# A change to a kernel

A Trainium2 kernel in raw Bass. Each change is traced through the code before it is run; then its result is given, and at the end why.

## The inputs

From the reference program:

~~~python
kernel_name = 'mk_adaln_d1_jaxref_r8_4522d5'
~~~

The reference program's inputs, by name, type and shape:

~~~text
L0_attn_x: float32 [4, 512, 128]
L0_attn_Wq: float32 [128, 128]
L0_attn_bq: float32 [128]
L0_attn_Wk: float32 [128, 128]
L0_attn_bk: float32 [128]
L0_attn_Wv: float32 [128, 128]
L0_attn_bv: float32 [128]
L0_attn_Wo: float32 [128, 128]
L0_attn_bo: float32 [128]
L0_attn_gamma: float32 [128]
L0_attn_beta: float32 [128]
L0_ffn_gate_w: float32 [128, 8]
L0_ffn_gate_b: float32 [8]
L0_ffn_w1: float32 [8, 128, 512]
L0_ffn_b1: float32 [8, 512]
L0_ffn_w2: float32 [8, 512, 128]
L0_ffn_b2: float32 [8, 128]
L0_ffn_ln_g: float32 [128]
L0_ffn_ln_b: float32 [128]
L0_c: float32 [4, 128]
L0_wmod: float32 [128, 768]
~~~

## The kernel

This version passes the check below. Parts that the changes do not touch are left out, as marked.

~~~python
from contextlib import ExitStack
import concourse.bass as bass
from concourse import mybir
F32 = mybir.dt.float32
F32R = mybir.dt.float32r
ALU = mybir.AluOpType
ACT = mybir.ActivationFunctionType
AX = mybir.AxisListType
P = 128
EPS = 1e-5
TEMP = 0.9
LOWEST = -3.0e38
def ds(i, n=1):
    return bass.ds(i, n)
def build(nc, x, wq, bq, wk, bk, wv, bv, wo, bo, gamma, beta, gate_w, gate_b, w1, b1, w2, b2,
          ln_g, ln_b, c, wmod, out):
    B, T, C = x.shape
    H, DH = 16, C // 16
    E, _, F = w1.shape
    TT = T // P
    NT = B * TT
    QUADS = H // 4
    FC = F // P
    N = B * T
    assert C == P and T == 512 and DH == 8 and FC == 4
# ... lines 26 to 32 stand in the diff
    NFILL = len(FILLS)
    AFTER = []
    for f in range(NFILL):
# ... lines 36 to 38 left out
             [(0, 3, 0), (0, 1, 128), (1, 3, 512), (1, 1, 640)],
             [(2, 3, 0), (2, 1, 128), (3, 3, 512), (3, 1, 640)],
             [(0, 2, 0), (2, 2, 256), (1, 2, 512), (3, 2, 768)]]
# ... lines 42 to 50 stand in the diff
    w1_v = w1.rearrange("e d f -> d e f")
    w2_v = w2.rearrange("e (k f) d -> f e k d", f=P)
    def row(v):
        return v.rearrange("(o n) -> o n", o=1).to_broadcast([P, v.shape[0]])
    with ExitStack() as whole:
        def sem(name):
            return whole.enter_context(nc.semaphore(name))
        def shared(name, shape, dt=F32):
            return whole.enter_context(nc.sbuf_tensor(name, shape, dt))
        xs = shared("xs", [P, NT, C])
        ident = shared("ident", [P, P])
        cols = shared("cols", [P, NROWS])
        half_neg = shared("half_neg", [P, NT])
        gate_out = shared("gate_out", [P, B, C])
        bias_out = shared("bias_out", [P, B, C])
        h2_hi = shared("h2_hi", [P, N], F32R)
        h2_lo = shared("h2_lo", [P, N], F32R)
        logits = shared("logits", [P, NT, E])
        gate_b_all = shared("gate_b_all", [P, E])
        w1_raw = shared("w1_raw", [P, 2, F])
        w2_raw = shared("w2_raw", [P, 2, FC, C])
        b2_rows = shared("b2_rows", [E, C])
        w_in = sem("w_in")
        go = sem("go")
        def wait_apart(eng, sem_, value):
            if not isinstance(value, int):
                value = eng.to_reg(value)
                eng.wait_ge(go, 1)
            eng.wait_ge(sem_, value)
        with ExitStack() as ctx:
# ... lines 81 to 84 left out
            mask = sb("mask", [P, T])
            rows = sb("rows", [NROWS, P])
            wqs, wks, wvs, wos = (sb(n, [P, C]) for n in ("wqs", "wks", "wvs", "wos"))
            gws = sb("gws", [P, E])
            wmods = sb("wmods", [P, 6 * C])
            bv_all, bo_all, gam_all, bet_all, lng_all, lnb_all = (
                sb(n, [P, C]) for n in ("bv_all", "bo_all", "gam_all", "bet_all", "lng_all", "lnb_all"))
# ... lines 92 to 95 left out
            gate_mid = sb("gate_mid", [P, B, C])
            bias_mid = sb("bias_mid", [P, B, C])
# ... lines 98 to 101 left out
            norm = sb("norm", [P, TT, C])
            hT = sb("hT", [P, T])
            q_out = sb("q_out", [P, 2, T], F32R)
            k_out = sb("k_out", [P, 2, T], F32R)
            v_all = sb("v_all", [P, B, TT, C])
            v_pad = sb("v_pad", [P, TT, H, 32])
            qa = sb("qa", [P, 2, 2, T], F32R)
            ka = sb("ka", [P, 2, 2, T], F32R)
            qb = sb("qb", [P, QUADS, 2, T], F32R)
            kb = sb("kb", [P, QUADS, 2, T], F32R)
            junk = sb("junk", [P, 2, T])
            maxes = sb("maxes", [P, H * TT])
            max_out = sb("max_out", [4 * TT, QUADS, 2, P], F32R)
# ... lines 115 to 120 stand in the diff
            ys = sb("ys", [P, TT, C])
            h2 = sb("h2", [P, T])
            S = ps("S", [P, 2, 1024])
            X = ps("X", [P, 2, 512])
# ... lines 125 to 131 stand in the diff
            mod_ps, gmid_ps, gout_ps, modc_set, clamped, modrow_set = map(sem, ("mod_ps", "gmid_ps", "gout_ps", "modc_set", "clamped", "modrow_set"))
            x_stat, x_aggr, x_var, x_rstd, x_norm = map(sem, ("x_stat", "x_aggr", "x_var", "x_rstd", "x_norm"))
            xT_ps, hT_set, q_ps, k_ps, v_ps = map(sem, ("xT_ps", "hT_set", "q_ps", "k_ps", "v_ps"))
            q_hi, q_lo, k_hi, k_lo, v_set, qk_saved = map(sem, ("q_hi", "q_lo", "k_hi", "k_lo", "v_set", "qk_saved"))
            a_in = [sem(f"a_in{s}") for s in range(2)]
            b_in = [sem(f"b_in{q}") for q in range(QUADS)]
            fill_ps, rowmax, maxT_ps, max_hi, max_lo, max_saved = map(sem, ("fill_ps", "rowmax", "maxT_ps", "max_hi", "max_lo", "max_saved"))
            vpad_set, unit_ps, exps, masked, pv_ps, o_out = map(sem, ("vpad_set", "unit_ps", "exps", "masked", "pv_ps", "o_out"))
            oT1_ps, rec_set, onorm_set, oT2_ps, oT_set, y_ps, y_set = map(sem, ("oT1_ps", "rec_set", "onorm_set", "oT2_ps", "oT_set", "y_ps", "y_set"))
# ... lines 141 to 156 stand in the diff
                for dst, src in ((bv_all, bv), (gam_all, gamma), (bet_all, beta), (lng_all, ln_g), (lnb_all, ln_b)):
                    sp.dma_start(dst[:], row(src)).then_inc(bcast_in, 16)
                for dst, src in ((bo_all, row(bo)), (gate_b_all, row(gate_b)), (wos, wo), (gws, gate_w), (b2_rows, b2)):
# ... lines 160 to 214 stand in the diff
                                   pattern=[[-1, P]], channel_multiplier=1).then_inc(ident_set, 1)
                pool.memset(half_neg[:], -0.5).then_inc(consts_set, 1)
                pool.memset(mask[:], 0.0).then_inc(consts_set, 1)
                pool.wait_ge(consts_set, 2)
# ... lines 219 to 224 stand in the diff
                    pool.wait_ge(var, b + 1)
                    pool.tensor_tensor(rstd[:], vare[:], half_neg[:, 0:TT], ALU.pow).then_inc(done, 1)
                with pool.Fori(0, B) as b:
                    inv_sqrt(x_var, x_rstd, b)
# ... lines 229 to 235 stand in the diff
                            elif u < 4:
                                v = probs[:, q % 2, ds(u * 1024, 1024)].rearrange("p (h c) -> p h c", h=2)[:, :, 0:2 * P]
                                pattern = [[0, 2], [0, 2], [1, P]]
                            else:
                                v = probs[:, q % 2, ds(u * 1024, 1024)].rearrange("p (h c) -> p h c", h=4)[:, :, 0:P]
# ... lines 241 to 243 left out
                def finish(b):
                    pool.tensor_tensor(xs[:, ds(TT * b, TT), :], xs[:, ds(TT * b, TT), :],
                                       bias_mid[:, ds(b), :].to_broadcast([P, TT, C]), ALU.add).then_inc(xb_set, 1)
# ... lines 247 to 253 stand in the diff
                attend(B - 1)
# ... lines 255 to 260 stand in the diff
                pe.wait_ge(sil_step, 4)
                pe.wait_ge(mod_in, 16)
                for n, j in enumerate((0, 1, 3, 4)):
                    mm = pe.matmul(O[:, n * B:(n + 1) * B], wmods[:, j * C:(j + 1) * C], silu[:], start=True, stop=True)
                mm.then_inc(mod_ps, 1)
                for j, bank, done in ((2, 0, gmid_ps), (5, 1, gout_ps)):
                    for b in range(B):
                        mm = pe.matmul(S[:, 0, ds(bank * 512 + b * C, C)], silu_wide[:, b, :], wmods[:, j * C:(j + 1) * C],
                                       start=True, stop=True)
                    mm.then_inc(done, 1)
                pe.wait_ge(proj_in, 48)
# ... lines 272 to 294 stand in the diff
                    for head, tile, col in FILLS[f]:
                        pair, rows_ = head // 2, slice(64 * (head % 2), 64 * (head % 2) + 64)
                        mm = pe.matmul(X[:, f % 2, col:col + P * (tile + 1)], qa[rows_, q % 2, pair, tile * P:(tile + 1) * P],
                                       ka[rows_, q % 2, pair, 0:P * (tile + 1)], start=True, stop=True, skip_group_check=True)
                    mm.then_inc(fill_ps, 1)
                def max_turn(b, q):
# ... lines 301 to 313 stand in the diff
                        mm = pe.matmul(S[:, slot, col:col + T - P * ch], kb[rows_, q, head // 2, ch * P:(ch + 1) * P],
                                       qb[rows_, q, head // 2, ch * P:T], start=True, stop=True, skip_group_check=True)
                    mm.then_inc(unit_ps, 1)
                def values(b, q, n):
                    ch, unit = PV_ORDER[n]
# ... lines 319 to 326 stand in the diff
                        mm = pe.matmul(O[32 * j:32 * j + 32, ch * P:T], v_pad[:, ch, 4 * q + j, :],
                                       probs[:, q % 2, at:at + T - P * ch], start=(n == 0), stop=(n == TT - 1),
                                       tile_position=(0, 32 * j), skip_group_check=True)
                    if n == TT - 1:
                        mm.then_inc(pv_ps, 1)
                def attend(b, nxt):
                    for q in range(QUADS):
                        for s in range(NFILL):
                            if s % 2 == 0:
                                scores(b, q, s // 2)
                            if nxt is not None:
                                rowmax_fill(nxt, q, s)
                                if s == 1 and q >= 1:
                                    max_turn(nxt, q - 1)
                            if s % 2 == 1 and s < 9 and q >= 1:
                                values(b, q - 1, s // 2)
                    if nxt is not None:
                        max_turn(nxt, QUADS - 1)
# ... lines 345 to 351 stand in the diff
                        bank = (M, O)[t % 2]
                        if t >= 2:
                            pe.wait_ge(onorm_set, TT * b + t - 1)
                        for q in range(QUADS):
                            mm = pe.transpose(bank[:, q * P:(q + 1) * P], o_spread[:, q, t * P:(t + 1) * P], ident[:])
                        mm.then_inc(oT1_ps, 1)
# ... lines 358 to 360 left out
                    mm.then_inc(oT2_ps, 1)
                    pe.wait_ge(oT_set, b + 1)
                    for t in range(TT):
                        mm = pe.matmul(O[:, t * C:(t + 1) * C], oT[:, t * P:(t + 1) * P], wos[:], start=True, stop=True)
                    mm.then_inc(y_ps, 1)
                    for t in range(TT):
# ... lines 367 to 379 stand in the diff
                for q in range(QUADS):
                    for f in range(NFILL):
                        rowmax_fill(0, q, f)
                    max_turn(0, q)
                with pe.Fori(0, B - 1) as b:
                    attend(b, b + 1)
                    finish(b, b + 1)
                attend(B - 1, None)
# ... lines 388 to 419 stand in the diff
                                           ACT.Exp, scale=SCALE).then_inc(exps, 1)
                        if q >= 1:
# ... lines 422 to 434 stand in the diff
                    finish(b)
                attend(B - 1)
# ... lines 437 to 442 stand in the diff
                dve.tensor_scalar(sil[:, 1, :], sil[:, 0, :], 1.0, None, ALU.add).then_inc(sil_step, 1)
                dve.wait_ge(sil_step, 1)
# ... lines 445 to 452 left out
                dve.tensor_scalar(modc[:, 1:4:2, :], mods[:, 1:4:2, :], 1.0, None, ALU.add).then_inc(modc_set, 1)
                def layer_stats(src, stat, aggr, var, b):
                    for t in range(TT):
                        dve.bn_stats(stats[:, t, :], src(t)).then_inc(stat, 1)
                    for t in range(TT):
                        wait_apart(dve, stat, TT * b + t + 1)
                        dve.bn_aggr(mv[:, t, :], stats[:, t, :]).then_inc(aggr, 1)
                    dve.wait_ge(aggr, TT * b + TT)
                    dve.tensor_scalar(vare[:], mv[:, :, 1], EPS, None, ALU.add).then_inc(var, 1)
                def normalise(src, dst, rs, done, b):
                    dve.wait_ge(rs, b + 1)
# ... lines 464 to 494 stand in the diff
                    g = S[:, 0, bank * 512:bank * 512 + 512].rearrange("p (b c) -> p b c", c=C)
                    dve.wait_ge(done, 1)
# ... lines 497 to 499 left out
                    dve.tensor_scalar(sign, twice, -1.0, None, ALU.add).then_inc(clamped, 1)
                    dve.scalar_tensor_tensor(out=size, in0=twice, scalar=-1.0, in1=g, op0=ALU.add, op1=ALU.mult).then_inc(clamped, 1)
# ... lines 502 to 504 left out
                    dve.tensor_tensor(g_dst[:], signed, wt[:].unsqueeze(1).to_broadcast([P, B, C]), ALU.mult).then_inc(modrow_set, 1)
                    dve.tensor_tensor(b_dst[:], signed, bs[:].unsqueeze(1).to_broadcast([P, B, C]), ALU.mult).then_inc(modrow_set, 1)
                def max_fill(b, q, f):
                    wait_apart(dve, fill_ps, NFILL * (QUADS * b + q) + f + 1)
                    k = AFTER[f] - len(FILLS[f])
                    for n, (head, tile, col) in enumerate(FILLS[f]):
                        if not (isinstance(b, int) and b == 0 and q == 0 and k + n < 2):
                            wait_apart(dve, rowmax, NMAX * (QUADS * b + q) + k + n - 1)
                        width = P * (tile + 1)
                        at = TT * (4 * q + head) + tile
                        dve.tensor_tensor_reduce(out=junk[:, (k + n) % 2, 0:width], in0=X[:, f % 2, col:col + width],
                                                 in1=mask[:, T - width:T], scale=1.0, scalar=LOWEST, op0=ALU.add,
# ... lines 517 to 523 stand in the diff
                    dve.scalar_tensor_tensor(out=max_out[:, q, 1, :], in0=turned, scalar=-1.0, in1=max_out[:, q, 0, :].bitcast(F32),
                                             op0=ALU.mult, op1=ALU.subtract).then_inc(max_lo, 1)
                def row_maxima(b):
                    for q in range(QUADS):
                        for f in range(NFILL):
                            max_fill(b, q, f)
                            if f == 1 and q >= 1:
                                max_split(b, q - 1)
# ... lines 532 to 545 stand in the diff
                    layer_stats(lambda t: ys[:, t, :], y_stat, y_aggr, y_var, b)
                    normalise(lambda t: ys[:, t, :], norm, y_rstd, y_norm, b)
                    dve.wait_ge(y_norm, TT * b + TT)
                    dve.tensor_tensor(ys[:], norm[:], gate_mid[:, ds(b), :].to_broadcast([P, TT, C]), ALU.mult).then_inc(y_gated, 1)
                    dve.wait_ge(y_gated, b + 1)
                    dve.wait_ge(xb_set, b + 1)
# ... lines 552 to 568 stand in the diff
                dve.wait_ge(modrow_set, 4)
                dve.wait_ge(late_in, 80)
                row_maxima(0)
                with dve.Fori(0, B - 1) as b:
# ... lines 573 to 575 left out
        with ExitStack() as ctx:
            def sb(name, shape, dt=F32):
                return ctx.enter_context(nc.sbuf_tensor(name, shape, dt))
            def ps(name, shape):
# ... lines 580 to 586 stand in the diff
            w2_hi = sb("w2_hi", [P, 2, FC, C], F32R)
            w2_lo = sb("w2_lo", [P, 2, FC, C], F32R)
            act_full = sb("act_full", [P, 2, HALF])
            act_hi = sb("act_hi", [P, SLOTS, HALF], F32R)
            act_lo = sb("act_lo", [P, SLOTS, HALF], F32R)
            gate_row = sb("gate_row", [P, 2, N])
            gated = sb("gated", [P, 2, HALF])
            acc = sb("acc", [P, N])
            order = sb("order", [P, E])
            top = sb("top", [P, 8, NT])
            pick = sb("pick", [P, 9, NT, E])
            gates = sb("gates", [P, NT, E])
            gatesT = sb("gatesT", [E, N])
# ... lines 600 to 603 left out
            outs = sb("outs", [P, 2, TT, C])
            H1 = ps("H1", [P, 2, HALF])
            Y = ps("Y", [P, 2, HALF])
            order_set, step, masked_exp, gates_set = map(sem, ("order_set", "step", "masked_exp", "gates_set"))
            gT_ps, gT_set, bias_ps, acc_init, gates_saved = map(sem, ("gT_ps", "gT_set", "bias_ps", "acc_init", "gates_saved"))
            row_in = [sem(f"row_in{s}") for s in range(2)]
            w_hi, w_lo = sem("w_hi"), sem("w_lo")
            h_ps, gelu_full, gelu_hi, lo_set = map(sem, ("h_ps", "gelu_full", "gelu_hi", "lo_set"))
            mm2, y_done, gate_done, acc_done = map(sem, ("mm2", "y_done", "gate_done", "acc_done"))
            xo_set, outT_ps, f_stat, f_aggr, f_var, f_rstd, f_norm, f_gated, f_out, stored = map(
                sem, ("xo_set", "outT_ps", "f_stat", "f_aggr", "f_var", "f_rstd", "f_norm", "f_gated", "f_out", "stored"))
            block = ctx.enter_context(nc.Block())
            @block.sync
            def _(sp):
# ... lines 618 to 620 left out
                def load_row(e, slot):
                    sp.dma_start(gate_row[:, slot, :], gates_dram[ds(e)].to_broadcast([P, N])).then_inc(row_in[slot], 16)
                for slot in range(2):
                    load_row(slot, slot)
                with sp.Fori(0, E // 2 - 1) as i:
                    sp.wait_ge(w_lo, 4 * i + 4)
                    sp.dma_start(w1_raw[:], w1_v[:, ds(2 * i + 2, 2), :]).then_inc(w_in, 16)
                    sp.dma_start(w2_raw[:], w2_v[:, ds(2 * i + 2, 2), :, :]).then_inc(w_in, 16)
                    for slot in range(2):
                        sp.wait_ge(gate_done, 4 * i + 2 * slot + 2)
                        load_row(2 * i + 2 + slot, slot)
# ... lines 632 to 636 left out
            def _(pool):
                for e in range(E):
                    pool.memset(order[:, e:e + 1], float(E - e)).then_inc(order_set, 1)
                for b in range(B):
# ... lines 641 to 652 stand in the diff
            @block.tensor
            def _(pe):
                def first(i, u):
                    e, half, k = u // UE, u // FC % 2, u % FC
                    if u % UE == 0:
                        pe.wait_ge(w_lo, 4 * i + 2 * e + 2)
                    if isinstance(i, int) and i == 0:
# ... lines 660 to 663 left out
                    for tb in range(2):
                        cols_ = slice(half * HALF + tb * 512, half * HALF + (tb + 1) * 512)
                        for n, (w, h) in enumerate(((w1_hi, h2_hi), (w1_hi, h2_lo), (w1_lo, h2_hi))):
# ... lines 667 to 669 left out
                def second(i, u):
                    e, half, k = u // UE, u // FC % 2, u % FC
                    pe.wait_ge(lo_set, 2 * UE * i + u + 1)
                    if k == 0:
                        done = 2 * e + half - 1
                        if not (isinstance(i, int) and 4 * i + done <= 0):
                            pe.wait_ge(gate_done, 4 * i + done)
                    for tb in range(2):
                        for n, (w, h) in enumerate(((w2_hi, act_hi), (w2_hi, act_lo), (w2_lo, act_hi))):
                            mm = pe.matmul(Y[:, half, tb * 512:(tb + 1) * 512], w[:, e, k, :],
# ... lines 680 to 682 left out
                for u in range(LAG):
                    first(0, u)
                pe.wait_ge(gates_set, 1)
                for t in range(NT):
                    mm = pe.transpose(Y[0:E, t // 8, (t % 8) * P:(t % 8 + 1) * P], gates[:, t, :], ident[:])
# ... lines 688 to 694 left out
                for u in range(2 * UE):
                    second(0, u)
                    first(u // (2 * UE) if u + LAG < 2 * UE else 1, (u + LAG) % (2 * UE))
                with pe.Fori(1, E // 2 - 1) as i:
                    for u in range(2 * UE):
                        second(i, u)
                        first(i if u + LAG < 2 * UE else i + 1, (u + LAG) % (2 * UE))
                last = E // 2 - 1
                for u in range(2 * UE):
                    second(last, u)
                    if u + LAG < 2 * UE:
                        first(last, u + LAG)
                for b in range(B):
                    pe.wait_ge(acc_done, 2 * E - 1 + b // 2)
                    if b == 0:
                        pe.wait_ge(gate_done, 2 * E)
                    for t in range(TT):
                        mm = pe.transpose(Y[:, b // 2, (b % 2) * 512 + t * P:(b % 2) * 512 + (t + 1) * P],
                                          acc[:, (b * TT + t) * P:(b * TT + t + 1) * P], ident[:])
                    mm.then_inc(outT_ps, 1)
            @block.scalar
            def _(act):
                act.wait_ge(masked_exp, 1)
                act.activation(pick[:, 7], pick[:, 6], ACT.Exp).then_inc(masked_exp, 1)
                def gelu(i, u):
                    e, half, k = u // UE, u // FC % 2, u % FC
                    n = 2 * UE * i + u
                    bias = cols[:, ds(2 * FC * i + FC * e + k)]
                    wait_apart(act, h_ps, n + 1)
                    if not (isinstance(i, int) and n < 2):
# ... lines 725 to 735 left out
            def _(dve):
# ... lines 737 to 764 left out
                dve.wait_ge(order_set, E)
# ... lines 766 to 779 left out
                for n in range(4):
                    dve.tensor_copy(gatesT[:, n * 512:(n + 1) * 512], Y[0:E, n // 2, (n % 2) * 512:(n % 2 + 1) * 512]).then_inc(gT_set, 1)
                for n in range(4):
                    dve.wait_ge(bias_ps, n + 1)
                    dve.tensor_copy(acc[:, n * 512:(n + 1) * 512], Y[:, n // 2, (n % 2) * 512:(n % 2 + 1) * 512]).then_inc(acc_init, 1)
# ... lines 785 to 792 left out
                def gate(i, g):
                    e, half = g // 2, g % 2
# ... lines 795 to 797 left out
                    if not (isinstance(i, int) and i == 0 and e == 0):
                        dve.wait_ge(acc_done, 4 * i + g - 1)
                    dve.tensor_tensor(gated[:, half, :], Y[:, half, :], gate_row[:, e, half * HALF:(half + 1) * HALF],
                                      ALU.mult).then_inc(gate_done, 1)
# ... lines 802 to 819 left out
                for b in range(B):
# ... lines 821 to 828 left out
                    dve.tensor_scalar(vare[:], mv[:, :, 1], EPS, None, ALU.add).then_inc(f_var, 1)
# ... lines 830 to 837 left out
                    dve.tensor_tensor(o, o, gate_out[:, b:b + 1, :].to_broadcast([P, TT, C]), ALU.mult).then_inc(f_gated, 1)
                    dve.wait_ge(f_gated, b + 1)
                    dve.wait_ge(xo_set, b + 1)
                    dve.tensor_tensor(o, o, xs[:, b * TT:(b + 1) * TT, :], ALU.add).then_inc(f_out, 1)
# ... lines 842 to 859 left out
~~~

## The check

Each version is built for the chip and then run in the instruction-level simulator with its race detector on. The run must end, and the outputs must be finite and agree with the reference within bounds. A version can fail by a data race, a semaphore race, a deadlock, NaN or inf, wrong values, a read of memory that it has not written, or a refusal by the build. The simulator fills memory that was never written with NaN and refuses most reads of bytes that still belong to an earlier tile.

## Change 1, to the kernel above

~~~diff
--- before.py
+++ after.py
@@ -26,7 +26,9 @@
     SCALE = float(DH) ** -0.5
     ROW_BQ, ROW_BK, ROW_C, NROWS = E * FC, E * FC + 1, E * FC + 2, E * FC + 2 + B
     Q_PIECE, K_PIECE = (0, 0, 1), (0, 1, 0)
-    MAX_ROW = 32
+    MAX_ROW = 3 * DH
+    ROWS = MAX_ROW + 2
+    ONE = 1
     FILLS = [[(0, 3, 0)], [(1, 3, 0)], [(0, 2, 0), (0, 0, 384)], [(1, 2, 0), (1, 0, 384)],
              [(2, 3, 0)], [(3, 3, 0)], [(2, 2, 0), (2, 0, 384)], [(3, 2, 0), (3, 0, 384)],
              [(0, 1, 0), (2, 1, 256)], [(1, 1, 0), (3, 1, 256)]]
@@ -42,9 +44,8 @@
     NU = len(UNITS)
     PLACE = {(h, ch): u * 1024 + col for u, parts in enumerate(UNITS) for h, ch, col in parts}
     PV_ORDER = [(0, 1), (1, 3), (3, 3), (2, 4)]
-    q_halves = nc.dram_tensor("q_halves", [B, 2, C, T], F32)
-    k_halves = nc.dram_tensor("k_halves", [B, 2, C, T], F32)
-    max_halves = nc.dram_tensor("max_halves", [B, 2, H, T], F32)
+    q_rows = nc.dram_tensor("q_rows", [B, H, ROWS, T], F32)
+    k_rows = nc.dram_tensor("k_rows", [B, H, ROWS, T], F32)
     gates_dram = nc.dram_tensor("gates_dram", [E, N], F32)
     x_v = x.rearrange("b (t p) c -> p (b t) c", p=P)
     out_v = out.rearrange("b (t p) c -> p (b t) c", p=P)
@@ -115,6 +116,7 @@
             probs = sb("probs", [P, 2, NU * 1024])
             clamp = probs[:, 0, 0:8 * B * C].rearrange("p (n b c) -> p n b c", b=B, c=C)
             o_spread = sb("o_spread", [P, QUADS, T])
+            ones = junk[0:B * H]
             rec = sb("rec", [P, TT, H])
             o_norm = sb("o_norm", [P, TT, C])
             oT = sb("oT", [P, T])
@@ -125,7 +127,7 @@
             O = ps("O", [P, 512])
             M = ps("M", [P, 512])
             rows_in, mod_in, proj_in, bcast_in, late_in = map(sem, ("rows_in", "mod_in", "proj_in", "bcast_in", "late_in"))
-            x_in = sem("x_in")
+            x_in, ones_saved = sem("x_in"), sem("ones_saved")
             ident_set, consts_set, zero_set = map(sem, ("ident_set", "consts_set", "zero_set"))
             cols_ps, cols_set = sem("cols_ps"), sem("cols_set")
             sil_exp, sil_step = sem("sil_exp"), sem("sil_step")
@@ -141,16 +143,19 @@
             y_stat, y_aggr, y_var, y_rstd, y_norm, y_gated, xb_set, x1_set = map(sem, ("y_stat", "y_aggr", "y_var", "y_rstd", "y_norm", "y_gated", "xb_set", "x1_set"))
             r_stat, r_aggr, r_var, r_rstd, r_norm, rT_ps = map(sem, ("r_stat", "r_aggr", "r_var", "r_rstd", "r_norm", "rT_ps"))
             h2hi_set, h2_set, h2lo_set, lg_ps, lg_set = map(sem, ("h2hi_set", "h2_set", "h2lo_set", "lg_ps", "lg_set"))
+            from_one = (x_in, hT_set, q_lo, k_lo, v_set, v_ps, qk_saved, x_norm, xT_ps,
+                        exps, h2hi_set, h2_set, lg_set, o_out, oT1_ps, pv_ps, y_ps, oT2_ps, lg_ps, max_saved)
             block = ctx.enter_context(nc.Block())
             @block.sync
             def _(sp):
+                sp.wait_ge(go, 1)
                 sp.dma_start(rows[0:E * FC, :], b1.rearrange("e (k f) -> (e k) f", f=P)).then_inc(rows_in, 16)
                 sp.dma_start(rows[ROW_BQ:ROW_BQ + 1, :], bq.rearrange("(o n) -> o n", o=1)).then_inc(rows_in, 16)
                 sp.dma_start(rows[ROW_BK:ROW_BK + 1, :], bk.rearrange("(o n) -> o n", o=1)).then_inc(rows_in, 16)
                 sp.dma_start(rows[ROW_C:NROWS, :], c).then_inc(rows_in, 16)
                 sp.dma_start(wmods[:], wmod).then_inc(mod_in, 16)
                 with sp.Fori(0, B) as b:
-                    sp.wait_ge(x_in, 16 * b)
+                    sp.wait_ge(x_in, ONE + 16 * b)
                     sp.dma_start(xs[:, ds(TT * b, TT), :], x_v[:, ds(TT * b, TT), :]).then_inc(x_in, 16)
                 for dst, src in ((wqs, wq), (wks, wk), (wvs, wv)):
                     sp.dma_start(dst[:], src).then_inc(proj_in, 16)
@@ -160,55 +165,54 @@
                     sp.dma_start(dst[:], src).then_inc(late_in, 16)
                 sp.dma_start(w1_raw[:], w1_v[:, 0:2, :]).then_inc(w_in, 16)
                 sp.dma_start(w2_raw[:], w2_v[:, 0:2, :, :]).then_inc(w_in, 16)
+                sp.wait_ge(zero_set, 5)
+                sp.dma_start(k_rows[:, :, MAX_ROW:ROWS, :].rearrange("b h r t -> (b h) (r t)"),
+                             ones[:].rearrange("p r t -> p (r t)")).then_inc(ones_saved, 16)
                 with sp.Fori(0, B) as b:
-                    sp.wait_ge(q_lo, b + 1)
-                    sp.dma_start(q_halves[ds(b)].rearrange("o s c t -> c (o s) t"), q_out[:].bitcast(F32)).then_inc(qk_saved, 16)
-                    sp.wait_ge(k_lo, b + 1)
-                    sp.dma_start(k_halves[ds(b)].rearrange("o s c t -> c (o s) t"), k_out[:].bitcast(F32)).then_inc(qk_saved, 16)
+                    for done, src, dst, piece in ((q_lo, q_out, q_rows, Q_PIECE), (k_lo, k_out, k_rows, K_PIECE)):
+                        sp.wait_ge(done, ONE + b + 1)
+                        rows_of = dst[ds(b)].rearrange("o h r t -> (o h) r t")
+                        for r, half in enumerate(piece):
+                            sp.dma_start(rows_of[:, DH * r:DH * (r + 1), :], src[:, half, :].bitcast(F32)).then_inc(qk_saved, 16)
                 def load_a(b, q):
-                    slot = q % 2
-                    if q >= 2:
-                        sp.wait_ge(b_in[q - 2], 96 * (b + 1))
-                    elif not (isinstance(b, int) and b == 0):
-                        sp.wait_ge(b_in[q + 2], 96 * b)
-                    for dst, src, piece in ((qa, q_halves, Q_PIECE), (ka, k_halves, K_PIECE)):
+                    if not (isinstance(b, int) and b == 0 and q < 2):
+                        sp.wait_ge(maxT_ps, QUADS * b + q - 1)
+                    for dst, src in ((qa, q_rows), (ka, k_rows)):
+                        heads = src[ds(b)].rearrange("o (g par) r t -> (o par) r g t", par=2)
                         for par in range(2):
-                            heads = src[ds(b)].rearrange("o s (g par i) t -> (o s) par i g t", par=2, i=DH)
-                            for r, half in enumerate(piece):
-                                at = 64 * par + DH * r
-                                sp.dma_start(dst[at:at + DH, slot, :, :].bitcast(F32),
-                                             heads[half, par, :, 2 * q:2 * q + 2, :]).then_inc(a_in[slot], 16)
-                def to_b(b, q):
-                    slot = q % 2
-                    sp.wait_ge(max_lo, QUADS * b + q + 1)
-                    sp.dma_start(max_halves[ds(b)].rearrange("o s h (t p) -> (h t) (o s) p", p=P)[4 * TT * q:4 * TT * (q + 1)],
-                                 max_out[:, q, :, :].bitcast(F32)).then_inc(max_saved, 16)
-                    sp.wait_ge(max_saved, 16 * (QUADS * b + q + 1))
+                            sp.dma_start(dst[64 * par:64 * par + MAX_ROW, q % 2].bitcast(F32),
+                                         heads[par, 0:MAX_ROW, 2 * q:2 * q + 2, :]).then_inc(a_in[q % 2], 16)
+                def load_b(b, q):
                     if not (isinstance(b, int) and b == 0):
                         sp.wait_ge(unit_ps, NU * (QUADS * (b - 1) + q + 1))
-                    for par in range(2):
-                        at = 64 * par + MAX_ROW
-                        rows_of = max_halves[ds(b)].rearrange("o s (g par) t -> (o s) par g t", par=2)
-                        sp.dma_start(qb[at:at + 2, q, :, :].bitcast(F32), rows_of[:, par, 2 * q:2 * q + 2, :]).then_inc(b_in[q], 16)
-                    for dst, src in ((qb, qa), (kb, ka)):
+                    for dst, src in ((kb, k_rows), (qb, q_rows)):
+                        heads = src[ds(b)].rearrange("o (g par) r t -> (o par) r g t", par=2)
+                        if dst is qb:
+                            sp.wait_ge(max_lo, QUADS * b + q + 1)
+                            for half in range(2):
+                                sp.dma_start(src[ds(b), 4 * q:4 * q + 4, MAX_ROW + half].rearrange("o h (t p) -> (o h) t p", p=P),
+                                             max_out[:, q, half, :].bitcast(F32)).then_inc(max_saved, 16)
+                            sp.wait_ge(max_saved, ONE + 32 * (QUADS * b + q + 1))
                         for par in range(2):
-                            at = 64 * par
-                            sp.dma_start(dst[at:at + 3 * DH, q, :, :].bitcast(F32),
-                                         src[at:at + 3 * DH, slot, :, :].bitcast(F32)).then_inc(b_in[q], 16)
+                            sp.dma_start(dst[64 * par:64 * par + ROWS, q].bitcast(F32),
+                                         heads[par, :, 2 * q:2 * q + 2, :]).then_inc(b_in[q], 16)
                 def stage(b):
+                    load_a(b, 0)
+                    load_a(b, 1)
                     for q in range(QUADS):
-                        load_a(b, q)
-                        if q >= 1:
-                            to_b(b, q - 1)
-                    to_b(b, QUADS - 1)
-                sp.wait_ge(qk_saved, 32 * B)
-                sp.wait_ge(zero_set, 6)
+                        load_b(b, q)
+                        if q + 2 < QUADS:
+                            load_a(b, q + 2)
+                sp.wait_ge(ones_saved, 16)
+                sp.wait_ge(qk_saved, ONE + 96 * B)
                 stage(0)
                 with sp.Fori(0, B - 1) as b:
                     stage(b + 1)
             @block.gpsimd
             def _(pool):
                 pool.memset(ident[:], 0.0).then_inc(ident_set, 1)
+                for s_ in from_one:
+                    pool.sem_inc(s_, ONE)
                 pool.sem_inc(go, 1)
                 pool.wait_ge(ident_set, 1)
                 pool.affine_select(out=ident[:], in_=ident[:], compare_op=ALU.not_equal, fill=1.0, base=0,
@@ -219,6 +223,8 @@
                 pool.affine_select(out=mask[:, T - P:T], in_=mask[:, T - P:T], compare_op=ALU.is_ge, fill=LOWEST, base=0,
                                    pattern=[[-1, P]], channel_multiplier=1).then_inc(consts_set, 1)
                 pool.memset(v_pad[:], 0.0).then_inc(consts_set, 1)
+                pool.memset(kb[:].bitcast(F32), 0.0).then_inc(zero_set, 1)
+                pool.memset(qb[:].bitcast(F32), 0.0).then_inc(zero_set, 1)
                 pool.wait_ge(consts_set, 4)
                 pool.memset(v_pad[:, :, :, DH:DH + 1], 1.0).then_inc(consts_set, 1)
                 def inv_sqrt(var, done, b):
@@ -229,7 +235,7 @@
                 def attend(b):
                     for q in range(QUADS):
                         for u in range(NU):
-                            wait_apart(pool, exps, NU * (QUADS * b + q) + u + 1)
+                            wait_apart(pool, exps, ONE + NU * (QUADS * b + q) + u + 1)
                             if u < 2:
                                 v = probs[:, q % 2, ds(u * 1024, 1024)].rearrange("p (h c) -> p h c", h=2)[:, :, 0:P]
                                 pattern = [[0, 2], [1, P]]
@@ -247,7 +253,7 @@
                     inv_sqrt(y_var, y_rstd, b)
                     inv_sqrt(r_var, r_rstd, b)
                 pool.wait_ge(modrow_set, 4)
-                pool.wait_ge(x_norm, NT)
+                pool.wait_ge(x_norm, ONE + NT)
                 with pool.Fori(0, B - 1) as b:
                     attend(b)
                     finish(b)
@@ -255,6 +261,7 @@
                 finish(B - 1)
             @block.tensor
             def _(pe):
+                pe.wait_ge(go, 1)
                 pe.wait_ge(ident_set, 2)
                 pe.wait_ge(rows_in, 64)
                 pe.transpose(M[:, 0:NROWS], rows[:], ident[0:NROWS, 0:NROWS]).then_inc(cols_ps, 1)
@@ -272,23 +279,23 @@
                 pe.wait_ge(cols_set, 1)
                 pe.wait_ge(modc_set, 2)
                 with pe.Fori(0, B) as b:
-                    pe.wait_ge(x_norm, TT * b + TT)
-                    pe.wait_ge(hT_set, b)
+                    pe.wait_ge(x_norm, ONE + TT * b + TT)
+                    pe.wait_ge(hT_set, ONE + b)
                     for t in range(TT):
                         mm = pe.transpose(M[:, t * P:(t + 1) * P], norm[:, t, :], ident[:])
                     mm.then_inc(xT_ps, 1)
-                    pe.wait_ge(hT_set, b + 1)
-                    pe.wait_ge(q_lo, b)
+                    pe.wait_ge(hT_set, ONE + b + 1)
+                    pe.wait_ge(q_lo, ONE + b)
                     pe.matmul(O[:], wqs[:], hT[:], start=True, stop=True).then_inc(q_ps, 1)
-                    pe.wait_ge(k_lo, b)
+                    pe.wait_ge(k_lo, ONE + b)
                     pe.matmul(X[:, 0, :], wks[:], hT[:], start=True, stop=True).then_inc(k_ps, 1)
-                    pe.wait_ge(v_set, b)
+                    pe.wait_ge(v_set, ONE + b)
                     for t in range(TT):
                         mm = pe.matmul(X[:, 1, t * C:(t + 1) * C], hT[:, t * P:(t + 1) * P], wvs[:], start=True, stop=True)
                     mm.then_inc(v_ps, 1)
                 def rowmax_fill(b, q, f):
                     if f == 0:
-                        pe.wait_ge(a_in[q % 2], 192 * (2 * b + q // 2 + 1))
+                        pe.wait_ge(a_in[q % 2], 64 * (2 * b + q // 2 + 1))
                     if not (isinstance(b, int) and b == 0 and q == 0 and f < 2):
                         before = AFTER[f - 2] if f >= 2 else AFTER[f - 2] - NMAX
                         pe.wait_ge(rowmax, NMAX * (QUADS * b + q) + before)
@@ -301,13 +308,13 @@
                     pe.wait_ge(rowmax, NMAX * (QUADS * b + q + 1))
                     pe.wait_ge(max_lo, QUADS * b + q)
                     if q == 0 and not (isinstance(b, int) and b == 0):
-                        pe.wait_ge(h2hi_set, b - 1)
-                        pe.wait_ge(h2_set, b - 1)
+                        pe.wait_ge(h2hi_set, ONE + b - 1)
+                        pe.wait_ge(h2_set, ONE + b - 1)
                     pe.transpose(M[0:4 * TT, 0:P], maxes[:, 4 * TT * q:4 * TT * (q + 1)], ident[:]).then_inc(maxT_ps, 1)
                 def scores(b, q, u):
                     if u == 0:
-                        pe.wait_ge(b_in[q], 96 * (b + 1))
-                    pe.wait_ge(exps, NU * QUADS * b + max(NU * q + u - 1, 0))
+                        pe.wait_ge(b_in[q], 64 * (b + 1))
+                    pe.wait_ge(exps, ONE + NU * QUADS * b + max(NU * q + u - 1, 0))
                     slot = (NU * q + u) % 2
                     for head, ch, col in UNITS[u]:
                         rows_ = slice(64 * (head % 2), 64 * (head % 2) + 64)
@@ -319,8 +326,8 @@
                     if n == 0:
                         if q == 0:
                             pe.wait_ge(vpad_set, b + 1)
-                            pe.wait_ge(lg_set, b)
-                        pe.wait_ge(o_out, QUADS * b + q)
+                            pe.wait_ge(lg_set, ONE + b)
+                        pe.wait_ge(o_out, ONE + QUADS * b + q)
                     pe.wait_ge(masked, NU * (QUADS * b + q) + unit + 1)
                     for j in range(4):
                         at = PLACE[j, ch]
@@ -345,7 +352,7 @@
                     for n in range(TT):
                         values(b, QUADS - 1, n)
                 def finish(b, nxt):
-                    pe.wait_ge(o_out, QUADS * b + QUADS)
+                    pe.wait_ge(o_out, ONE + QUADS * b + QUADS)
                     if nxt is not None:
                         pe.wait_ge(max_lo, QUADS * nxt + QUADS)
                     for t in range(TT):
@@ -367,13 +374,13 @@
                         pe.wait_ge(r_norm, TT * b + t + 1)
                         mm = pe.transpose(M[:, t * P:(t + 1) * P], norm[:, t, :], ident[:])
                     mm.then_inc(rT_ps, 1)
-                    pe.wait_ge(h2_set, b + 1)
+                    pe.wait_ge(h2_set, ONE + b + 1)
                     for t in range(TT):
                         mm = pe.matmul(O[:, t * E:(t + 1) * E], h2[:, t * P:(t + 1) * P], gws[:], start=True, stop=True)
                     mm.then_inc(lg_ps, 1)
-                pe.wait_ge(q_lo, B)
-                pe.wait_ge(k_lo, B)
-                pe.wait_ge(v_set, B)
+                pe.wait_ge(q_lo, ONE + B)
+                pe.wait_ge(k_lo, ONE + B)
+                pe.wait_ge(v_set, ONE + B)
                 pe.wait_ge(clamped, 8)
                 pe.wait_ge(consts_set, 5)
                 pe.wait_ge(late_in, 80)
@@ -388,32 +395,33 @@
                 finish(B - 1, None)
             @block.scalar
             def _(act):
+                act.wait_ge(go, 1)
                 act.wait_ge(cols_ps, 1)
                 act.activation(cols[:], M[:, 0:NROWS], ACT.Copy).then_inc(cols_set, 1)
                 act.wait_ge(cols_set, 1)
                 act.activation(sil[:, 0, :], cols[:, ROW_C:ROW_C + B], ACT.Exp, scale=-1.0).then_inc(sil_exp, 1)
                 with act.Fori(0, B) as b:
                     act.wait_ge(modc_set, 2)
-                    wait_apart(act, xT_ps, b + 1)
-                    wait_apart(act, v_ps, b)
+                    wait_apart(act, xT_ps, ONE + b + 1)
+                    wait_apart(act, v_ps, ONE + b)
                     act.activation(hT[:], M[:], ACT.Identity, scale=modc[:, 1, ds(b)], bias=modc[:, 0, ds(b)]).then_inc(hT_set, 1)
-                    act.wait_ge(qk_saved, 32 * b)
+                    act.wait_ge(qk_saved, ONE + 32 * b)
                     act.wait_ge(q_ps, b + 1)
                     act.activation(q_out[:, 0, :], O[:], ACT.Identity, bias=cols[:, ROW_BQ:ROW_BQ + 1]).then_inc(q_hi, 1)
                     act.wait_ge(k_ps, b + 1)
                     act.activation(k_out[:, 0, :], X[:, 0, :], ACT.Identity, bias=cols[:, ROW_BK:ROW_BK + 1]).then_inc(k_hi, 1)
                 def o_copy(b, q):
-                    act.wait_ge(pv_ps, QUADS * b + q + 1)
+                    act.wait_ge(pv_ps, ONE + QUADS * b + q + 1)
                     if q == 0:
-                        act.wait_ge(oT1_ps, TT * b)
+                        act.wait_ge(oT1_ps, ONE + TT * b)
                     act.activation(o_spread[:, q, :], O[:], ACT.Copy).then_inc(o_out, 1)
                 def attend(b):
-                    wait_apart(act, pv_ps, QUADS * b)
+                    wait_apart(act, pv_ps, ONE + QUADS * b)
                     act.activation(v_pad[:, :, :, 0:DH], v_all[:, ds(b), :, :].rearrange("p o t (h i) -> p (o t) h i", i=DH),
                                    ACT.Copy).then_inc(vpad_set, 1)
                     for q in range(QUADS):
                         if q >= 2:
-                            act.wait_ge(pv_ps, QUADS * b + q - 1)
+                            act.wait_ge(pv_ps, ONE + QUADS * b + q - 1)
                         for u in range(NU):
                             act.wait_ge(unit_ps, NU * (QUADS * b + q) + u + 1)
                             act.activation(probs[:, q % 2, u * 1024:(u + 1) * 1024], S[:, (NU * q + u) % 2, :],
@@ -422,13 +430,13 @@
                             o_copy(b, q - 1)
                     o_copy(b, QUADS - 1)
                 def finish(b):
-                    act.wait_ge(oT2_ps, b + 1)
-                    act.wait_ge(y_ps, b)
+                    act.wait_ge(oT2_ps, ONE + b + 1)
+                    act.wait_ge(y_ps, ONE + b)
                     act.activation(oT[:], M[:], ACT.Copy).then_inc(oT_set, 1)
                     wait_apart(act, rT_ps, b + 1)
                     act.activation(h2_hi[:, ds(T * b, T)], M[:], ACT.Identity, scale=modc[:, 3, ds(b)],
                                    bias=modc[:, 2, ds(b)]).then_inc(h2hi_set, 1)
-                act.wait_ge(v_set, B)
+                act.wait_ge(v_set, ONE + B)
                 act.wait_ge(consts_set, 5)
                 with act.Fori(0, B - 1) as b:
                     attend(b)
@@ -437,6 +445,8 @@
                 finish(B - 1)
             @block.vector
             def _(dve):
+                dve.wait_ge(go, 1)
+                dve.memset(ones, 1.0).then_inc(zero_set, 1)
                 dve.memset(qa[:].bitcast(F32), 0.0).then_inc(zero_set, 1)
                 dve.memset(ka[:].bitcast(F32), 0.0).then_inc(zero_set, 1)
                 dve.wait_ge(sil_exp, 1)
@@ -464,31 +474,32 @@
                     for t in range(TT):
                         dve.tensor_scalar(dst[:, t, :], src(t), mv[:, t, 0:1], rstd[:, t:t + 1],
                                           ALU.subtract, ALU.mult).then_inc(done, 1)
-                with dve.Fori(0, B) as b:
-                    def tile_of_x(t):
-                        return xs[:, ds(TT * b + t), :].rearrange("p o c -> p (o c)")
-                    dve.wait_ge(x_in, 16 * b + 16)
-                    wait_apart(dve, x_norm, TT * b)
-                    layer_stats(tile_of_x, x_stat, x_aggr, x_var, b)
-                    dve.wait_ge(xT_ps, b)
-                    normalise(tile_of_x, norm, x_rstd, x_norm, b)
+                def tile_of_x(b):
+                    return lambda t: xs[:, ds(TT * b + t), :].rearrange("p o c -> p (o c)")
+                def x_stats(b):
+                    dve.wait_ge(x_in, ONE + 16 * b + 16)
+                    wait_apart(dve, x_norm, ONE + TT * b)
+                    layer_stats(tile_of_x(b), x_stat, x_aggr, x_var, b)
+                def project(b, nxt):
+                    dve.wait_ge(xT_ps, ONE + b)
+                    normalise(tile_of_x(b), norm, x_rstd, x_norm, b)
+                    if nxt is not None:
+                        x_stats(nxt)
                     dve.wait_ge(q_hi, b + 1)
                     dve.scalar_tensor_tensor(out=q_out[:, 1, :], in0=O[:], scalar=cols[:, ROW_BQ:ROW_BQ + 1],
                                              in1=q_out[:, 0, :].bitcast(F32), op0=ALU.add, op1=ALU.subtract).then_inc(q_lo, 1)
                     dve.wait_ge(k_hi, b + 1)
                     dve.scalar_tensor_tensor(out=k_out[:, 1, :], in0=X[:, 0, :], scalar=cols[:, ROW_BK:ROW_BK + 1],
                                              in1=k_out[:, 0, :].bitcast(F32), op0=ALU.add, op1=ALU.subtract).then_inc(k_lo, 1)
-                    dve.wait_ge(v_ps, b + 1)
+                    dve.wait_ge(v_ps, ONE + b + 1)
                     dve.wait_ge(bcast_in, 80)
                     dve.tensor_tensor(v_all[:, ds(b), :, :].rearrange("p o t c -> p (o t) c"),
                                       X[:, 1, :].rearrange("p (t c) -> p t c", c=C),
                                       bv_all[:].unsqueeze(1).to_broadcast([P, TT, C]), ALU.add).then_inc(v_set, 1)
-                dve.memset(qb[:].bitcast(F32), 0.0).then_inc(zero_set, 1)
-                dve.memset(kb[:].bitcast(F32), 0.0).then_inc(zero_set, 1)
-                dve.wait_ge(zero_set, 4)
-                for par in range(2):
-                    at = 64 * par + MAX_ROW
-                    dve.memset(kb[at:at + 2].bitcast(F32), 1.0).then_inc(zero_set, 1)
+                x_stats(0)
+                with dve.Fori(0, B - 1) as b:
+                    project(b, b + 1)
+                project(B - 1, None)
                 for n, (done, bank, wt, bs, g_dst, b_dst) in enumerate((
                         (gmid_ps, 0, gam_all, bet_all, gate_mid, bias_mid),
                         (gout_ps, 1, lng_all, lnb_all, gate_out, bias_out))):
@@ -517,7 +528,7 @@
                                                  op1=ALU.max, accum_out=maxes[:, at:at + 1]).then_inc(rowmax, 1)
                 def max_split(b, q):
                     dve.wait_ge(maxT_ps, QUADS * b + q + 1)
-                    dve.wait_ge(max_saved, 16 * QUADS * b)
+                    dve.wait_ge(max_saved, ONE + 32 * QUADS * b)
                     turned = M[0:4 * TT, 0:P]
                     dve.tensor_scalar(max_out[:, q, 0, :], turned, -1.0, None, ALU.mult).then_inc(max_hi, 1)
                     dve.wait_ge(max_hi, QUADS * b + q + 1)
@@ -532,14 +543,14 @@
                     max_split(b, QUADS - 1)
                 def finish(b):
                     for t in range(TT):
-                        dve.wait_ge(oT1_ps, TT * b + t + 1)
+                        dve.wait_ge(oT1_ps, ONE + TT * b + t + 1)
                         o = (M, O)[t % 2][:].rearrange("p (h i) -> p h i", i=32)
                         dve.reciprocal(rec[:, t, :], o[:, :, DH]).then_inc(rec_set, 1)
                         dve.wait_ge(rec_set, TT * b + t + 1)
-                        dve.wait_ge(oT2_ps, b)
+                        dve.wait_ge(oT2_ps, ONE + b)
                         dve.tensor_tensor(o_norm[:, t, :].rearrange("p (h i) -> p h i", i=DH), o[:, :, 0:DH],
                                           rec[:, t, :].unsqueeze(2).to_broadcast([P, H, DH]), ALU.mult).then_inc(onorm_set, 1)
-                    dve.wait_ge(y_ps, b + 1)
+                    dve.wait_ge(y_ps, ONE + b + 1)
                     dve.tensor_tensor(ys[:], O[:].rearrange("p (t c) -> p t c", c=C),
                                       bo_all[:].unsqueeze(1).to_broadcast([P, TT, C]), ALU.add).then_inc(y_set, 1)
                     wait_apart(dve, y_set, b + 1)
@@ -552,17 +563,15 @@
                     x1 = xs[:, ds(TT * b, TT), :]
                     dve.tensor_tensor(x1, x1, ys[:], ALU.add).then_inc(x1_set, 1)
                     wait_apart(dve, x1_set, b + 1)
-                    def tile_of_x(t):
-                        return xs[:, ds(TT * b + t), :].rearrange("p o c -> p (o c)")
-                    layer_stats(tile_of_x, r_stat, r_aggr, r_var, b)
-                    normalise(tile_of_x, norm, r_rstd, r_norm, b)
+                    layer_stats(tile_of_x(b), r_stat, r_aggr, r_var, b)
+                    normalise(tile_of_x(b), norm, r_rstd, r_norm, b)
                     dve.wait_ge(rT_ps, b + 1)
-                    dve.wait_ge(h2hi_set, b + 1)
-                    dve.wait_ge(lg_ps, b)
+                    dve.wait_ge(h2hi_set, ONE + b + 1)
+                    dve.wait_ge(lg_ps, ONE + b)
                     dve.tensor_scalar(h2[:], M[:], modc[:, 3, ds(b)], modc[:, 2, ds(b)], ALU.mult, ALU.add).then_inc(h2_set, 1)
-                    dve.wait_ge(h2_set, b + 1)
+                    dve.wait_ge(h2_set, ONE + b + 1)
                     dve.tensor_tensor(h2_lo[:, ds(T * b, T)], h2[:], h2_hi[:, ds(T * b, T)].bitcast(F32), ALU.subtract).then_inc(h2lo_set, 1)
-                    dve.wait_ge(lg_ps, b + 1)
+                    dve.wait_ge(lg_ps, ONE + b + 1)
                     dve.tensor_tensor(logits[:, ds(TT * b, TT), :], O[:, 0:TT * E].rearrange("p (t e) -> p t e", e=E),
                                       gate_b_all[:].unsqueeze(1).to_broadcast([P, TT, E]), ALU.add).then_inc(lg_set, 1)
                 dve.wait_ge(consts_set, 3)
@@ -580,7 +589,7 @@
                 return ctx.enter_context(nc.psum_tensor(name, shape, F32))
             HALF = N // 2
             UE = 2 * FC
-            LAG = 2
+            LAG = 3
             SLOTS = 4
             w1_hi = sb("w1_hi", [P, 2, F], F32R)
             w1_lo = sb("w1_lo", [P, 2, F], F32R)
@@ -641,12 +650,17 @@
                     v = xs[:, b * TT:(b + 1) * TT, :]
                     pool.tensor_tensor(v, v, bias_out[:, b:b + 1, :].to_broadcast([P, TT, C]), ALU.add).then_inc(xo_set, 1)
                 pool.wait_ge(acc_init, 4)
-                with pool.Fori(0, E) as e:
-                    for half in range(2):
-                        pool.wait_ge(gate_done, 2 * e + half + 1)
-                        a = acc[:, half * HALF:(half + 1) * HALF]
-                        pool.wait_ge(acc_done, 2 * e)
-                        pool.tensor_tensor(a, a, gated[:, half, :], ALU.add).then_inc(acc_done, 1)
+                def add(e, half):
+                    pool.wait_ge(gate_done, 2 * e + half + 1)
+                    if not (isinstance(e, int) and e == 0):
+                        pool.wait_ge(acc_done, 2 * e + half - 1)
+                    a = acc[:, half * HALF:(half + 1) * HALF]
+                    pool.tensor_tensor(a, a, gated[:, half, :], ALU.add).then_inc(acc_done, 1)
+                add(0, 0)
+                add(0, 1)
+                with pool.Fori(1, E) as e:
+                    add(e, 0)
+                    add(e, 1)
                 for b in range(B):
                     pool.wait_ge(f_var, b + 1)
                     pool.tensor_tensor(rstd[:], vare[:], half_neg[:, 0:TT], ALU.pow).then_inc(f_rstd, 1)
~~~

### Trace

1. The hunks, in order.
 - Constants: `MAX_ROW` 32 becomes 24, with `ROWS` 26 and `ONE` 1.
 - DRAM: three half tensors become `q_rows` and `k_rows`, each [B, H, 26, T].
 - `ones` aliases `junk[0:B*H]`; `ones_saved` is new.
 - `from_one` lists semaphores that Pool raises by one before `go`.
 - SP: starts on `go`, saves the ones, makes six q/k saves per batch, and has new `load_a`/`load_b`.
 - Pool: zeroes `kb` and `qb`.
 - PE, ACT, DVE: waits shift by `ONE`; `a_in` counts 64, `b_in` 64.
 - DVE: `ones` memset, x loop split into `x_stats`/`project`, `max_saved` counts 32.
 - Second phase: `LAG` 2 to 3, and Pool's `add` waits per half.

2. Sizes. `acc[:, n * 512 ...]` for four n covers N, so N = 2048, B = 4, H = 16. `ones` has 64 partitions of 2·512 floats. Its destination `k_rows[:, :, 24:26, :]` as `(b h) (r t)` is also 64 × 1024. The source is written by `dve.memset(ones, 1.0)`.

3. Is `zero_set` able to reach 5? Pool's `kb` and `qb` memsets give 2, and DVE's `ones`, `qa`, `ka` give 3. The total is 5, with no partial wait printed. Neither producer needs SP's later work to get there: closed.

4. Can `max_fill` overwrite `junk` while the ones save reads it? DVE waits `fill_ps`, which follows PE's `a_in`, which follows `load_a`, issued after `sp.wait_ge(ones_saved, 16)`. Closed.

5. Is the raised baseline visible before any use? Pool issues every `pool.sem_inc(s_, ONE)` ahead of `pool.sem_inc(go, 1)`; SP, PE, ACT and DVE each wait `go`. Printed waits on the listed semaphores carry `ONE`, for instance `pool.wait_ge(x_norm, ONE + NT)`. Any unprinted use cannot be checked.

6. `load_a` reuse. For (b, q) = (0, 2) SP waits `maxT_ps` ≥ 1: PE transposed the maxima of q = 0 after `rowmax` of that q, so the readers of slot 0 are finished. For (1, 0) it waits 3, which is the transpose for q = 2, the previous user of slot 0. For (3, 3) it waits 14, again the turn two earlier. Four DMAs give 64 per turn, and PE's `64 * (2 * b + q // 2 + 1)` matches. The next turn on that slot starts only after a transpose that follows the reads.

7. Can the new SP order deadlock? `load_b(0, 0)` waits `max_lo` ≥ 1. DVE's `max_split(0, 0)` comes after f = 1 of q = 1, whose `load_a` was issued first. `load_a(0, 2)` follows and needs one transpose. `load_b(0, 1)` needs `max_split(0, 1)` in q = 2, already loaded. In the next batch `load_b(1, 0)` waits `unit_ps` ≥ NU, the end of `scores(0, 0)`, issued by PE among the fills of q = 0. `load_b(1, 1)` needs the scores of q = 1, before q = 3 fills are wanted. The chain advances.

8. `load_b` contents: the maxima go into `q_rows` rows 24 and 25, then `sp.wait_ge(max_saved, ONE + 32 * (QUADS * b + q + 1))` counts both 16s before `qb` reads. For q = 0, b = 0 that is 33, the full total of two DMAs. DVE's reuse of `max_out` at b = 1 waits 129 = 1 + 4·32, also full. Partitions 26–63 of each half stay zero from Pool's memsets.

9. `qk_saved`. SP's loop now runs three pieces for q and three for k: `for r, half in enumerate(piece): sp.dma_start(...).then_inc(qk_saved, 16)`. Each batch adds 6·16 = 96, and SP's own end wait `ONE + 96 * B` = 385 agrees. ACT guards the reuse of `q_out` and `k_out` with `act.wait_ge(qk_saved, ONE + 32 * b)`. Does 32 still mean all of the earlier batch?
 At b = 0 it waits 1, correct. At b = 1 it waits 33, while batch 0 ends at 97. At b = 2 it waits 65 and needs 193; at b = 3 it waits 97 and needs 289. The old pair of DMAs made 32 right; six make it short.

10. Does another edge order the saves before the writes? For b = 1 ACT also waits `xT_ps`, `v_ps`, `q_ps` and `k_ps`. PE reaches `q_ps` = 2 through `q_lo` ≥ 2, which is DVE's increment after reading PSUM. None of these depends on the completion of a DMA in batch 0. DVE's write to `q_out[:, 1, :]` waits only `q_hi`. Nothing else stands between the saves and the overwrites.

11. What satisfies 33? Baseline 1 plus two increments' worth, but three q saves are issued back to back after `q_lo`, with three k saves after `k_lo`, and no wait separates one save from the next. The Trainium skill's page "DMA: Bandwidth & Descriptors" says completion is not FIFO per issuing engine and that DMAs in flight on one semaphore can fill one another's count. Thus 33 may come from different pairs, or from partial increments of several saves. The wait has no unique set of increments: a semaphore race at b = 1. Behind it, ACT's `q_out[:, 0, :]` write can meet an unfinished read by piece 0 or 1, and `k_out` likewise: a data race on the same bytes.

12. DVE loop split. `x_stats(1)` waits `x_norm` ≥ 5, the four normalisations of batch 0, before changing `stats` and `mv`. Pool reads `vare` before `x_rstd`, on which `normalise` waits, and the next `x_var` comes after those `x_norm` increments. `x_in` is serialised by SP's `ONE + 16 * b`. Closed.

13. Second phase. `add(1, 0)` waits `acc_done` ≥ 1, which is `add(0, 0)`, and `gate_done` ≥ 3; `add(1, 1)` waits 2. Each half's predecessor is covered. For `LAG` 3, the `H1` and slot-reuse waits are among the lines left out, so nothing is concluded there.

14. DMA views. The [128, T] source against a [16, 8, T] destination matches in element count and order; whether the builder accepts differing ranks is not settled by the printed lines.

15. Forecast. The certain fault is the ACT wait left at 32 per batch against 96. It exists at b = 1 on every schedule, as the ordering is absent rather than late. The ambiguous wait on `qk_saved` is met first, one instruction before the unordered `q_out` write. A semaphore race is therefore expected first, with a data race report on `q_out` as the near alternative.

Verdict before the run: it fails with a semaphore race (chance of passing: 4 in 100).

### Result

The version failed with a semaphore race.

~~~text
SemaphoreRace: Activation (I-1570) waits for semaphore $137 qk_saved >= 33, which can be met by SP (I-112) (incremented it to 17), SP (I-117) (incremented it to 33) and also by SP (I-125) (incremented it to 81), SP (I-126) (incremented it to 97): on hardware the wait may pass after either.
~~~

## Trying a fix

Steps 9 and 11 found this: Activation waits for `qk_saved` >= 33 at b = 1, while SP's six saves end at 97; I-112, I-117, I-125 and I-126 are competing increments. The repair must count all 96; the end wait already does.

~~~diff
--- before.py
+++ after.py
@@ -406,5 +406,5 @@
                     wait_apart(act, v_ps, ONE + b)
                     act.activation(hT[:], M[:], ACT.Identity, scale=modc[:, 1, ds(b)], bias=modc[:, 0, ds(b)]).then_inc(hT_set, 1)
-                    act.wait_ge(qk_saved, ONE + 32 * b)
+                    act.wait_ge(qk_saved, ONE + 96 * b)
                     act.wait_ge(q_ps, b + 1)
                     act.activation(q_out[:, 0, :], O[:], ACT.Identity, bias=cols[:, ROW_BQ:ROW_BQ + 1]).then_inc(q_hi, 1)
~~~

At b = 1 the wait becomes 97, which only all six saves of batch 0 can supply. SP starts the next saves after `q_lo`, which follows ACT's write behind this wait, so later increments cannot fill the count and both output buffers are free. No wait of those saves depends on ACT's next batch, so no deadlock is added. The remaining risk is a hidden fault around `LAG = 3` or the new DMA views, whose neighbouring lines are partly left out. Chance of passing: 85 in 100.

The patched version passed the check.

The run confirms that asking for all six saves removes the report, and that no second fault shows in the simulator; the patched version was not run on a chip. The patch cures the fault and keeps the whole change. ACT's write of `q_out` also waits for the three k saves, since both groups count on `qk_saved`; the kernel before the change joined its q and k saves in the same way. No other printed place needs mending.

## Why change 1 failed

The rule comes from the message and from the Trainium skill's DMA page: DMAs in flight on one semaphore fill one another's count, so a wait proves that they have all landed only when it asks for their full total. Before the change, 32 per batch was the whole of two saves, and this protected the reuse of both buffers. The data could be wrong on a chip too: ACT or DVE could overwrite `q_out` or `k_out` under a running save (not run).

The trace in hindsight. The forecast was right. Steps 9 and 11 decided it. Step 11's "no wait separates one save from the next" is false at one place: `sp.wait_ge(done, ONE + b + 1)` on `k_lo` stands between the third and fourth saves. It tests production, not a save's completion, so the finding holds. Step 10's "None of these depends on the completion of a DMA in batch 0" holds for the saves only: `xT_ps` follows the loads of x, which count on `x_in`. Those loads do not order the saves, so its conclusion stands. Step 15's "one instruction before" is two: the `q_ps` wait stands between. Step 14's doubt is settled: the build accepted the views. Steps 5 and 13 left points on unprinted lines; the patched version answers them for the simulator only. The data race on `q_out` was not reported, and the patched wait removes it.

To carry over. When one DMA is split into several on the same semaphore, recount every wait on it, including a buffer-reuse wait on another engine. Each must ask for the full total of all the DMAs it guards, and any increment that it does not count must be ordered after the wait or after the increments that it counts.
